# A change to a kernel

A Trainium2 kernel in raw Bass for eight cores. Each change is traced through the code before it is run; then its result is given, and at the end why.

## The inputs

From the reference program:

~~~python
kernel_name = 'mk_xattn_seq_d2_seqx_r4_f3e587'
~~~

The reference program's inputs, by name, type and shape, before any split over the cores:

~~~text
x: float32 [16, 128, 512]
ctx_2048: float32 [16, 128, 512]
mask_1x1xSxS2_fc1: float32 [1, 1, 128, 128]
mask_Bx1xSxS2_ff1: float32 [16, 1, 128, 128]
mask_BxS2_bf1: bool [16, 128]
L0_xattn_ln1_s: float32 [512]
L0_xattn_ln1_b: float32 [512]
L0_xattn_w_qkv: float32 [512, 1536]
L0_xattn_b_qkv: float32 [1536]
L0_xattn_w_ao: float32 [512, 512]
L0_xattn_b_ao: float32 [512]
L0_xattn_ln2_s: float32 [512]
L0_xattn_ln2_b: float32 [512]
L0_xattn_w_q: float32 [512, 512]
L0_xattn_b_q: float32 [512]
L0_xattn_w_kv: float32 [512, 1024]
L0_xattn_b_kv: float32 [1024]
L0_xattn_w_co: float32 [512, 512]
L0_xattn_b_co: float32 [512]
L0_xattn_ln3_s: float32 [512]
L0_xattn_ln3_b: float32 [512]
L0_xattn_w1: float32 [512, 2048]
L0_xattn_b1: float32 [2048]
L0_xattn_w2: float32 [2048, 512]
L0_xattn_b2: float32 [512]
L1_xattn_ln1_w: float32 [512]
L1_xattn_ln1_b: float32 [512]
L1_xattn_q_w: float32 [512, 512]
L1_xattn_q_b: float32 [512]
L1_xattn_k_w: float32 [512, 512]
L1_xattn_k_b: float32 [512]
L1_xattn_v_w: float32 [512, 512]
L1_xattn_v_b: float32 [512]
L1_xattn_cproj_w: float32 [512, 512]
L1_xattn_cproj_b: float32 [512]
L1_xattn_ln2_w: float32 [512]
L1_xattn_ln2_b: float32 [512]
L1_xattn_fc_w: float32 [512, 2048]
L1_xattn_fc_b: float32 [2048]
L1_xattn_proj_w: float32 [2048, 512]
L1_xattn_proj_b: float32 [512]
~~~

## The kernel

This version passes the check below.

~~~python
from contextlib import ExitStack
import numpy as np
import concourse.bass as bass
from concourse import mybir
F32 = mybir.dt.float32
F32R = mybir.dt.float32r
U8 = mybir.dt.uint8
ALU = mybir.AluOpType
ACT = mybir.ActivationFunctionType
P = 128
CORES = 8
BATCH, S, D = 16, 128, 512
NB = BATCH // CORES
TOK = NB * S
NH, HD = 16, 32
KC = D // P
HALF = KC // 2
HJ = P // HD
F = 2048
HC = F // P
TAIL = 4
TILES = NB * KC
EPS = 1e-5
SCALE = float(HD) ** -0.5
NEG = 10000.0
BIG = 3.4028234663852886e38
PACE = {("K", 0): 1, ("K", 1): 2, ("K", 2): 1, ("Q", 0): 1, ("S", 0): 1, ("O", 1): 2, ("Z", 4): 1,
        "V": 2, "H": 2, "F": 1, "G": 2}
EARLY = 4
STAGES = 6
SLOTS = 16
LEAD, LATE_LEAD = 11, 13
LOAD_LAG = 2
KEY_LAG = 1
FIRST_OUT = 4
FIRST_SUM = 5
TURN_LAG = 4
EXP_LAG = 1
SUM_LAG = 2
ALTERNATE = 30
PROBS = 6
S_BANKS, T_BANKS, P_BANKS = 3, 3, 2
QK_RING, H_RING, H_TMP, ROWS_RING, PT_RING = 4, 6, 4, 3, 2
def scores_and_context(a, fillers):
    steps = []
    for i in range(2, TILES + TURN_LAG):
        steps += fillers.get(i, []) + ([("S", a, i)] if i < TILES else [])
        t = i - TURN_LAG
        steps += ([("T", a, t)] if t >= 0 else []) + ([("A", a, t - 1)] if t >= 1 else [])
        steps += [("O", a, 0)] if t == FIRST_OUT else []
    return steps + fillers.get("context", []) + [("A", a, TILES - 1), ("O", a, 1)] + fillers.get("norm", [])
def norm_turn(l):
    return [("Z", l, b) for b in range(NB)]
def mlp(m):
    steps = [("H", m, 0), ("H", m, 1), ("H", m, 2)]
    for i in range(HC - TAIL):
        steps += [("F", m, i), ("H", m, i + 3)]
    return steps + [("H", m, HC - 1)] + [("G", m, b) for b in range(NB)]
SCHEDULE = (
    norm_turn(0) + [("K", 1, 0), ("K", 1, 1)]
    + [("K", 0, 0), ("Q", 0, 0), ("K", 0, 1), ("Q", 0, 1), ("K", 0, 2), ("K", 0, 3), ("S", 0, 0), ("Q", 0, 2),
       ("S", 0, 1), ("Q", 0, 3)]
    + scores_and_context(0, {3: [("V", 0, 0)], 4: [("V", 0, 1)], 6: [("K", 1, 2)], "context": [("K", 1, 3)],
                             "norm": [("V", 1, 0), ("Z", 1, 0), ("Z", 1, 1), ("V", 1, 1)]})
    + [("Q", 1, 0), ("Q", 1, 1), ("S", 1, 0), ("S", 1, 1), ("Q", 1, 2), ("Q", 1, 3)]
    + scores_and_context(1, {"norm": [("V", 2, 0), ("Z", 2, 0), ("Z", 2, 1), ("V", 2, 1)]})
    + mlp(0) + [("K", 2, 0), ("K", 2, 1)] + norm_turn(3) + [("K", 2, 2), ("K", 2, 3)]
    + [("Q", 2, 0), ("Q", 2, 1), ("S", 2, 0), ("S", 2, 1), ("Q", 2, 2), ("Q", 2, 3)]
    + scores_and_context(2, {"norm": [("Z", 4, 0), ("Z", 4, 1)]})
    + mlp(1))
AT = {step: n for n, step in enumerate(SCHEDULE)}
CHUNKS, FIRST_USE, LAST_USE = [], [], []
for _n, (_kind, _a, _i) in enumerate(SCHEDULE):
    _new = ([(_kind, _a, _i)] if _kind in "KQHF" else
            [(_kind, _a, _c) for _c in range(KC)] if _kind in "VO" and ("chunks", _kind, _a) not in AT else
            [("F", _a, HC - TAIL + _c) for _c in range(TAIL)] if _kind == "G" and _i == 0 else [])
    if _kind in "VO":
        AT[("chunks", _kind, _a)] = _n
    CHUNKS += _new
    FIRST_USE += [_n] * len(_new)
    LAST_USE += [AT[_kind, _a, NB - 1] if _kind in "VOG" else _n] * len(_new)
CHUNK = {name: n for n, name in enumerate(CHUNKS)}
def order(kinds):
    return [s for s in SCHEDULE if s[0] in kinds]
P_FILLS = []
for _s in SCHEDULE:
    if _s[0] in "KQVO":
        P_FILLS.append(_s)
    elif _s[0] == "F" and _s[2] == 0:
        P_FILLS += [("G", _s[1], _b) for _b in range(NB)]
S_FILLS = order("HS")
T_FILLS = []
for _s in SCHEDULE:
    if _s[0] == "T":
        T_FILLS.append(_s)
    elif _s[0] == "Z":
        T_FILLS += [(*_s, _half) for _half in range(2)]
QK = order("KQ")
VALUES = order("V")
SUMS = order("OG")
HIDDEN = order("H")
SHARES = order("F")
TILE = [("S", a, i) for a in range(3) for i in range(TILES)]
NORMS = [(l, b) for l in range(5) for b in range(NB)]
ROWS = [("V", 0), ("O", 0), ("V", 1), ("O", 1), ("V", 2), ("G", 0), ("O", 2), ("G", 1)]
ROW_LOADS = {("Z", 1, 0): [("O", 1)], ("Q", 1, 0): [("V", 2)], ("S", 1, 0): [("G", 0)], ("H", 0, 4): [("O", 2)],
             ("Q", 2, 0): [("G", 1)]}
BLOCKS = [("O", 0), ("O", 1), ("G", 0), ("O", 2), ("G", 1)]
VECTORS = [f"{n}{l}" for l in range(5) for n in ("ln_s", "ln_b")] + [f"bk{a}" for a in range(3)] \
    + [f"b1_{m}" for m in range(2)] + [f"bq{a}" for a in range(3)]
COL, N_COLS = {}, 0
for _v in VECTORS:
    COL[_v] = N_COLS
    N_COLS += HC if _v.startswith("b1_") else KC
def nth(order_of, name):
    return order_of.index(name) + 1
def lo_on_pool(n):
    return n % 2 == 1 if n < ALTERNATE else SCHEDULE[SPLIT_AT[n]][0] not in "HF"
def los(n, pool):
    return sum(lo_on_pool(k) == pool for k in range(n + 1))
def plan_splits():
    plan, done = {-1: range(EARLY)}, EARLY
    for s, (kind, a, i) in enumerate(SCHEDULE):
        pace = PACE.get(kind, PACE.get((kind, i if kind == "O" else a), 0))
        used = sum(f <= s for f in FIRST_USE)
        left = next((n for n, last in enumerate(LAST_USE) if last >= s), len(CHUNKS))
        needed = sum(f <= s + 2 for f in FIRST_USE)
        lead = LEAD if s < AT["O", 0, 1] else LATE_LEAD
        upto = min(len(CHUNKS), max(min(used + lead, left + SLOTS, done + pace), needed))
        plan[s] = range(done, max(done, upto))
        done = plan[s].stop
    return plan
SPLITS = plan_splits()
def due_splits(step):
    return SPLITS[step]
SPLIT_AT = {n: s for s in range(-1, len(SCHEDULE)) for n in due_splits(s)}
def due_loads(step):
    def target(s):
        lag = min(LOAD_LAG, s // 6)
        return min(len(CHUNKS), due_splits(s - lag).stop + STAGES) if s >= 0 else STAGES
    return range(target(step - 1) if step >= 0 else 0, target(step))
def softmax_at(step, lag):
    kind, a, i = step
    if kind == "S" and i >= lag:
        return [("S", a, i - lag)]
    if kind == "T" and i + TURN_LAG in range(TILES, TILES + lag):
        return [("S", a, i + TURN_LAG - lag)]
    return []
def build(nc, a, out):
    ctx = ExitStack()
    with ctx:
        def sb(name, shape, dt=F32):
            return ctx.enter_context(nc.sbuf_tensor(name, shape, dt))
        def psum(name):
            return ctx.enter_context(nc.psum_tensor(name, [P, 512], F32))
        def sem(name):
            return ctx.enter_context(nc.semaphore(name))
        w_stage = sb("w_stage", [P, STAGES, D])
        w_hi = sb("w_hi", [P, SLOTS, D], F32R)
        w_lo = sb("w_lo", [P, SLOTS, D], F32R)
        x = sb("x", [P, NB, D])
        z = sb("z", [P, NB, D])
        src_tmp = sb("src_tmp", [P, NB, KC, S])
        src_hi = sb("src_hi", [P, KC, TOK], F32R)
        src_lo = sb("src_lo", [P, KC, TOK], F32R)
        ctx_hi, ctx_lo = src_hi, src_lo
        enc_hi = sb("enc_hi", [P, KC, TOK], F32R)
        enc_lo = sb("enc_lo", [P, KC, TOK], F32R)
        qh_hi = sb("qh_hi", [P, H_RING, TOK], F32R)
        qh_lo = sb("qh_lo", [P, H_RING, TOK], F32R)
        qk_tmp = sb("qk_tmp", [P, QK_RING, TOK])
        k_dense = sb("k_dense", [P, 2, KC, 2, TOK], F32R)
        k_diag = sb("k_diag", [P, KC, 2, NB, HJ * S], F32R)
        v = sb("v", [P, 2, NB, D])
        probs = sb("probs", [P, PROBS, HJ * S])
        probsT = sb("probsT", [P, PT_RING, HJ * S])
        enc_raw = probs[:, 0:2, :].rearrange("p i (c t) -> p (i c) t", t=TOK)
        h_tmp = probs[:, 2:4, :].rearrange("p i (c t) -> p (i c) t", t=TOK)
        mask0 = sb("mask0", [P, S])
        mask0_add = sb("mask0_add", [P, S])
        mask1 = sb("mask1", [P, NB, S])
        mask1_add = sb("mask1_add", [P, NB, S])
        keys = sb("keys", [P, NB, S], U8)
        keys_add = sb("keys_add", [P, NB, S])
        cols = sb("cols", [P, N_COLS])
        rows = sb("rows", [P, ROWS_RING, D])
        ident = sb("ident", [P, P])
        bn = sb("bn", [P, NB, 6])
        stats = sb("stats", [P, NB, 2])
        var_eps = sb("var_eps", [P, NB])
        rstd = sb("rstd", [P, NB])
        minus_half = sb("minus_half", [P, 1])
        mn = sb("mn", [P, len(TILE), HJ])
        sums = sb("sums", [P, len(TILE), HJ])
        rsum = sb("rsum", [P, len(TILE), HJ])
        s_banks = [psum(f"s_bank{i}") for i in range(S_BANKS)]
        t_banks = [psum(f"t_bank{i}") for i in range(T_BANKS)]
        p_banks = [psum(f"p_bank{i}") for i in range(P_BANKS)]
        w_loaded = [sem(f"w_loaded{i}") for i in range(STAGES)]
        x_loaded = [sem(f"x_loaded{b}") for b in range(NB)]
        enc_loaded = sem("enc_loaded")
        cols_loaded = sem("cols_loaded")
        masks_loaded = sem("masks_loaded")
        rows_loaded = [sem(f"rows_loaded{i}") for i in range(ROWS_RING)]
        k_placed = [sem(f"k_placed{c}") for c in range(KC)]
        stored = sem("stored")
        ident_done = sem("ident_done")
        zeros_done = sem("zeros_done")
        cols_scaled = sem("cols_scaled")
        mask_terms = sem("mask_terms")
        w_hi_done = sem("w_hi_done")
        w_lo_dve = sem("w_lo_dve")
        w_lo_pool = sem("w_lo_pool")
        enc_hi_done = sem("enc_hi_done")
        enc_lo_done = sem("enc_lo_done")
        p_full = sem("p_full")
        s_full = sem("s_full")
        h_full = sem("h_full")
        f_used = sem("f_used")
        z_full = sem("z_full")
        t_full = sem("t_full")
        av_full = sem("av_full")
        ln_step = sem("ln_step")
        var_done = sem("var_done")
        rstd_done = sem("rstd_done")
        half_done = sem("half_done")
        z_done = sem("z_done")
        src_act = sem("src_act")
        src_dve = sem("src_dve")
        src_hi_done = sem("src_hi_done")
        src_lo_first = sem("src_lo_first")
        src_lo_last = sem("src_lo_last")
        qk_done = sem("qk_done")
        qk_hi_done = sem("qk_hi_done")
        qk_lo_done = sem("qk_lo_done")
        v_done = sem("v_done")
        masked = sem("masked")
        min_done = sem("min_done")
        exp_done = sem("exp_done")
        rsum_done = sem("rsum_done")
        pt_done = sem("pt_done")
        probs_done = sem("probs_done")
        ctx_hi_done = sem("ctx_hi_done")
        ctx_lo_done = sem("ctx_lo_done")
        res_biased = sem("res_biased")
        sum_done = sem("sum_done")
        h_done = sem("h_done")
        h_hi_done = sem("h_hi_done")
        h_lo_done = sem("h_lo_done")
        def p_bank(fill):
            return p_banks[P_FILLS.index(fill) % P_BANKS]
        def s_bank(fill):
            return s_banks[S_FILLS.index(fill) % S_BANKS]
        def t_bank(fill):
            return t_banks[T_FILLS.index(fill) % T_BANKS]
        def chunk_split(n):
            return (w_lo_pool, los(n, True)) if lo_on_pool(n) else (w_lo_dve, los(n, False))
        def chunk_used(n):
            kind, g, i = CHUNKS[n]
            if kind in "KQ":
                return p_full, nth(P_FILLS, (kind, g, i))
            if kind in "VO":
                return p_full, nth(P_FILLS, (kind, g, NB - 1))
            if kind == "H":
                return h_full, nth(HIDDEN, (kind, g, i))
            if i < HC - TAIL:
                return f_used, nth(SHARES, (kind, g, i))
            return p_full, nth(P_FILLS, ("G", g, NB - 1))
        def p_taken(fill):
            if fill[0] in "KQ":
                return qk_done, nth(QK, fill)
            if fill[0] == "V":
                return v_done, nth(VALUES, fill)
            return sum_done, nth(SUMS, fill)
        def s_taken(fill):
            if fill[0] == "H":
                return h_done, nth(HIDDEN, fill)
            return mask_read(TILE.index(fill))
        def mask_read(t):
            return (masked, t + 1) if t < 2 * TILES else (min_done, HJ * (t + 1))
        def t_taken(fill):
            if fill[0] == "Z":
                return src_taken(*fill[1:])
            return ctx_lo_done, TILES * fill[1] + fill[2] + 1
        def src_taken(l, b, half):
            if b == NB - 1 and half:
                return src_dve, l + 1
            return src_act, (2 * NB - 1) * l + 2 * b + half + 1
        def src_split(l, b):
            return (src_lo_last, l + 1) if b == NB - 1 else (src_lo_first, (NB - 1) * l + b + 1)
        def k_order(g, c):
            return nth(QK, ("K", g, c))
        def batch(b):
            return slice(b * S, (b + 1) * S)
        def block(c):
            return slice(c * P, (c + 1) * P)
        def row_loaded(key):
            k = ROWS.index(key)
            return rows_loaded[k % ROWS_RING], 16 * (k // ROWS_RING + 1)
        def row(key):
            return rows[:, ROWS.index(key) % ROWS_RING, :]
        blk = ctx.enter_context(nc.Block())
        @blk.sync
        def _(sp):
            def load_weights(step):
                for n in due_loads(step):
                    if n >= STAGES:
                        sp.wait_ge(*chunk_split(n - STAGES))
                    sp.dma_start(w_stage[:, n % STAGES, :], a["weights"][n]).then_inc(w_loaded[n % STAGES], 16)
            def load_row(key):
                k = ROWS.index(key)
                if k >= ROWS_RING:
                    old = ROWS[k - ROWS_RING]
                    if old[0] == "V":
                        sp.wait_ge(v_done, nth(VALUES, ("V", old[1], NB - 1)))
                    else:
                        sp.wait_ge(res_biased, NB * nth(BLOCKS, old))
                sp.dma_start(rows[:, k % ROWS_RING, :], a["rows"][k:k + 1, :].to_broadcast([P, D]))\
                    .then_inc(rows_loaded[k % ROWS_RING], 16)
            def place_keys(g, c):
                sp.wait_ge(qk_lo_done, k_order(g, c))
                if g:
                    sp.wait_ge(s_full, TILES * (g - 1) + KC * (NB - 1) + c + 1)
                else:
                    sp.wait_ge(zeros_done, 2)
                for j in range(HJ):
                    part = slice(j * HD, (j + 1) * HD)
                    sp.dma_start(k_diag[part, c, :, :, batch(j)].bitcast(F32),
                                 k_dense[part, g % 2, c, :, :].bitcast(F32).rearrange("p e (b k) -> p e b k", b=NB))\
                        .then_inc(k_placed[c], 16)
            for b in range(NB):
                sp.dma_start(x[:, b, :], a["x"][b]).then_inc(x_loaded[b], 16)
            sp.dma_start(w_stage[:, 0, :], a["weights"][0]).then_inc(w_loaded[0], 16)
            sp.dma_start(enc_raw, a["enc"]).then_inc(enc_loaded, 16)
            sp.dma_start(cols[:], a["cols"]).then_inc(cols_loaded, 16)
            for n in due_loads(-1)[1:]:
                sp.dma_start(w_stage[:, n, :], a["weights"][n]).then_inc(w_loaded[n], 16)
            for key in ROWS[:ROWS_RING]:
                load_row(key)
            key_due = {}
            for g in range(3):
                for c in range(KC):
                    at = max(AT["K", g, c], AT["S", g - 1, KC * (NB - 1) + c] if g else 0)
                    key_due.setdefault(at + KEY_LAG, []).append((g, c))
            for n, step in enumerate(SCHEDULE):
                for g, c in key_due.get(n, []):
                    place_keys(g, c)
                load_weights(n)
                if step == ("K", 1, 0):
                    sp.dma_start(mask0[:], a["mask0"]).then_inc(masks_loaded, 16)
                    sp.dma_start(mask1[:], a["mask1"]).then_inc(masks_loaded, 16)
                    sp.dma_start(keys[:], a["keys"].rearrange("(o b) k -> o b k", o=1).to_broadcast([P, NB, S]))\
                        .then_inc(masks_loaded, 16)
                for key in ROW_LOADS.get(step, []):
                    load_row(key)
            for b in range(NB):
                sp.wait_ge(sum_done, len(SUMS) - NB + b + 1)
                sp.dma_start(out[b], x[:, b, :]).then_inc(stored, 16)
            sp.wait_ge(stored, 16 * NB)
        @blk.tensor
        def _(pe):
            def await_bank(fills, banks, taken, fill):
                n = fills.index(fill)
                if n >= banks:
                    pe.wait_ge(*taken(fills[n - banks]))
            def await_all(signals):
                for signal in signals:
                    pe.wait_ge(*signal)
            def columns(dst, n, hi, lo, lo_ready):
                pe.wait_ge(*chunk_split(n))
                w = n % SLOTS
                for c in range(KC):
                    nc.tensor.matmul(dst, w_hi[:, w, block(c)], hi[:, c, :], start=(c == 0), stop=False)
                for c in range(KC):
                    nc.tensor.matmul(dst, w_lo[:, w, block(c)], hi[:, c, :], start=False, stop=False)
                await_all(lo_ready)
                for c in range(KC):
                    last = nc.tensor.matmul(dst, w_hi[:, w, block(c)], lo[:, c, :], start=False, stop=(c == KC - 1))
                return last
            def rows_product(dst, n, hi, lo, first, final):
                pe.wait_ge(*chunk_split(n))
                w = n % SLOTS
                nc.tensor.matmul(dst, hi, w_hi[:, w, :], start=first, stop=False)
                nc.tensor.matmul(dst, hi, w_lo[:, w, :], start=False, stop=False)
                return nc.tensor.matmul(dst, lo, w_hi[:, w, :], start=False, stop=final)
            def source_of(kind, g):
                if g and kind in "KV":
                    return enc_hi, enc_lo, [(enc_hi_done, KC)], [(enc_lo_done, KC)]
                l = g if kind != "H" else (2, 4)[g]
                l = 3 if kind != "H" and g == 2 else l
                return src_hi, src_lo, [(src_hi_done, NB * (l + 1))], [src_split(l, b) for b in range(NB)]
            def keys_queries(step):
                kind, g, c = step
                hi, lo, hi_ready, lo_ready = source_of(kind, g)
                await_all(hi_ready)
                await_bank(P_FILLS, P_BANKS, p_taken, step)
                columns(p_bank(step)[:, 0:TOK], CHUNK[step], hi, lo, lo_ready).then_inc(p_full, 1)
            def values(step):
                kind, g, b = step
                hi, lo, _, lo_ready = source_of(kind, g)
                await_all(lo_ready)
                await_bank(P_FILLS, P_BANKS, p_taken, step)
                for c in range(KC):
                    last = rows_product(p_bank(step)[:], CHUNK["V", g, c], hi[:, c, batch(b)], lo[:, c, batch(b)],
                                        c == 0, c == KC - 1)
                last.then_inc(p_full, 1)
            def scores(step):
                _, g, i = step
                b, c = divmod(i, KC)
                pe.wait_ge(qk_lo_done, nth(QK, ("Q", g, c)))
                pe.wait_ge(k_placed[c], 16 * HJ * (g + 1))
                await_bank(S_FILLS, S_BANKS, s_taken, step)
                dst = s_bank(step)
                nc.tensor.matmul(dst[:], qh_hi[:, c, batch(b)], k_diag[:, c, 0, b, :], start=True, stop=False)
                nc.tensor.matmul(dst[:], qh_lo[:, c, batch(b)], k_diag[:, c, 0, b, :], start=False, stop=False)
                nc.tensor.matmul(dst[:], qh_hi[:, c, batch(b)], k_diag[:, c, 1, b, :], start=False, stop=True)\
                    .then_inc(s_full, 1)
            def turn(step):
                _, g, i = step
                t = TILES * g + i
                pe.wait_ge(probs_done, t + 1)
                await_bank(T_FILLS, T_BANKS, t_taken, step)
                for j in range(HJ):
                    last = nc.tensor.transpose(t_bank(step)[:, batch(j)], probs[:, t % PROBS, batch(j)], ident[:])
                last.then_inc(t_full, 1)
            def contexts(step):
                _, g, i = step
                b, c = divmod(i, KC)
                t = TILES * g + i
                pe.wait_ge(v_done, nth(VALUES, ("V", g, b)))
                pe.wait_ge(pt_done, t + 1)
                dst = t_bank(("T", g, i))
                for j in range(HJ):
                    h = HJ * c + j
                    last = nc.tensor.matmul(dst[j * HD:(j + 1) * HD, 0:S], v[:, g % 2, b, h * HD:(h + 1) * HD],
                                            probsT[:, t % PT_RING, batch(j)], start=True, stop=True)
                last.then_inc(av_full, 1)
            def project(step):
                _, g, b = step
                await_bank(P_FILLS, P_BANKS, p_taken, step)
                for c in range(KC):
                    pe.wait_ge(ctx_lo_done, TILES * g + KC * b + c + 1)
                    last = rows_product(p_bank(step)[:], CHUNK["O", g, c], ctx_hi[:, c, batch(b)],
                                        ctx_lo[:, c, batch(b)], c == 0, c == KC - 1)
                last.then_inc(p_full, 1)
            def norm(step):
                _, l, b = step
                pe.wait_ge(z_done, nth(NORMS, (l, b)))
                for half in range(2):
                    await_bank(T_FILLS, T_BANKS, t_taken, (*step, half))
                    for c in range(HALF):
                        last = nc.tensor.transpose(t_bank((*step, half))[:, block(c)], z[:, b, block(HALF * half + c)],
                                                   ident[:])
                    last.then_inc(z_full, 1)
            def hidden(step):
                _, m, i = step
                hi, lo, hi_ready, lo_ready = source_of("H", m)
                await_all(hi_ready)
                await_bank(S_FILLS, S_BANKS, s_taken, step)
                columns(s_bank(step)[:, 0:TOK], CHUNK[step], hi, lo, lo_ready).then_inc(h_full, 1)
            def share(m, i, b):
                r = i % H_RING
                pe.wait_ge(h_lo_done, nth(HIDDEN, ("H", m, i)))
                return rows_product(p_bank(("G", m, b))[:], CHUNK["F", m, i], qh_hi[:, r, batch(b)],
                                    qh_lo[:, r, batch(b)], i == 0, i == HC - 1)
            def shares(step):
                _, m, i = step
                for b in range(NB):
                    if i == 0:
                        await_bank(P_FILLS, P_BANKS, p_taken, ("G", m, b))
                    last = share(m, i, b)
                last.then_inc(f_used, 1)
            def last_shares(step):
                _, m, b = step
                for i in range(HC - TAIL, HC):
                    last = share(m, i, b)
                last.then_inc(p_full, 1)
            pe.wait_ge(ident_done, 2)
            doing = {"K": keys_queries, "Q": keys_queries, "V": values, "S": scores, "T": turn, "A": contexts,
                     "O": project, "Z": norm, "H": hidden, "F": shares, "G": last_shares}
            for step in SCHEDULE:
                doing[step[0]](step)
        @blk.scalar
        def _(act):
            def round_weights(step):
                for n in due_splits(step):
                    act.wait_ge(w_loaded[n % STAGES], 16 * (n // STAGES + 1))
                    if n >= SLOTS:
                        act.wait_ge(*chunk_used(n - SLOTS))
                    nc.scalar.activation(w_hi[:, n % SLOTS, :], w_stage[:, n % STAGES, :], ACT.Copy)\
                        .then_inc(w_hi_done, 1)
            def keys_queries(step):
                kind, g, c = step
                n = QK.index(step)
                act.wait_ge(p_full, nth(P_FILLS, step))
                if n >= QK_RING:
                    act.wait_ge(qk_lo_done, n - QK_RING + 1)
                at = COL[f"b{kind.lower()}{g}"] + c
                nc.scalar.activation(qk_tmp[:, n % QK_RING, :], p_bank(step)[:, 0:TOK], ACT.Identity,
                                     bias=cols[:, at:at + 1], scale=(-SCALE if kind == "Q" else 1.0))\
                    .then_inc(qk_done, 1)
            def exps(step):
                _, g, i = step
                t = TILES * g + i
                for j in range(HJ):
                    act.wait_ge(min_done, HJ * t + j + 1)
                    part = probs[:, t % PROBS, batch(j)]
                    e = nc.scalar.activation(part, part, ACT.Exp, bias=mn[:, t, j:j + 1], scale=-1.0,
                                             accum_out=sums[:, t, j:j + 1])
                e.then_inc(exp_done, 1)
            def turned(step):
                _, g, i = step
                t = TILES * g + i
                act.wait_ge(t_full, t + 1)
                if t >= PT_RING:
                    act.wait_ge(av_full, t - PT_RING + 1)
                nc.scalar.activation(probsT[:, t % PT_RING, :], t_bank(step)[:], ACT.Copy).then_inc(pt_done, 1)
            def norm(step):
                _, l, b = step
                if l:
                    act.wait_ge(*src_split(l - 1, b))
                for half in range(2 if b < NB - 1 else 1):
                    act.wait_ge(z_full, 2 * NORMS.index((l, b)) + half + 1)
                    for c in range(HALF * half, HALF * (half + 1)):
                        s, o = COL[f"ln_s{l}"] + c, COL[f"ln_b{l}"] + c
                        last = nc.scalar.activation(src_tmp[:, b, c, :], t_bank((*step, half))[:, block(c % HALF)],
                                                    ACT.Identity, bias=cols[:, o:o + 1], scale=cols[:, s:s + 1])
                    last.then_inc(src_act, 1)
            def hidden(step):
                _, m, i = step
                n = HIDDEN.index(step)
                act.wait_ge(h_full, n + 1)
                if n >= H_TMP:
                    act.wait_ge(h_lo_done, n - H_TMP + 1)
                at = COL[f"b1_{m}"] + i
                nc.scalar.activation(h_tmp[:, n % H_TMP, :], s_bank(step)[:, 0:TOK], ACT.Gelu_apprx_tanh,
                                     bias=cols[:, at:at + 1]).then_inc(h_done, 1)
            act.wait_ge(enc_loaded, 16)
            for c in range(KC):
                nc.scalar.activation(enc_hi[:, c, :], enc_raw[:, c, :], ACT.Copy).then_inc(enc_hi_done, 1)
            round_weights(-1)
            act.wait_ge(cols_scaled, 1)
            doing = {"K": keys_queries, "Q": keys_queries, "T": turned, "Z": norm, "H": hidden}
            for n, step in enumerate(SCHEDULE):
                for tile in softmax_at(step, EXP_LAG):
                    exps(tile)
                if step[0] in doing:
                    doing[step[0]](step)
                round_weights(n)
        @blk.vector
        def _(dve):
            ln_steps = 2
            normed = set()
            def statistics(l, batches):
                done = ln_steps * NORMS.index((l, batches[0]))
                for b in batches:
                    if l:
                        dve.wait_ge(sum_done, nth(SUMS, (*BLOCKS[l - 1], b)))
                    else:
                        dve.wait_ge(x_loaded[b], 16)
                    nc.vector.bn_stats(bn[:, b, :], x[:, b, :]).then_inc(ln_step, 1)
                done += len(batches)
                for n, b in enumerate(batches):
                    dve.wait_ge(ln_step, done - len(batches) + n + 1)
                    nc.vector.bn_aggr(stats[:, b, :], bn[:, b, :]).then_inc(ln_step, 1)
                done += len(batches)
                for n, b in enumerate(batches):
                    dve.wait_ge(ln_step, done - len(batches) + n + 1)
                    nc.vector.tensor_scalar(var_eps[:, b:b + 1], stats[:, b, 1:2], EPS, None, ALU.add)\
                        .then_inc(var_done, 1)
            def normalised(l, b):
                dve.wait_ge(rstd_done, nth(NORMS, (l, b)))
                if l:
                    dve.wait_ge(z_full, 2 * nth(NORMS, (l - 1, b)))
                nc.vector.tensor_scalar(z[:, b, :], x[:, b, :], stats[:, b, 0:1], rstd[:, b:b + 1], ALU.subtract,
                                        ALU.mult).then_inc(z_done, 1)
            def split_weights(step):
                for n in due_splits(step):
                    if not lo_on_pool(n):
                        dve.wait_ge(w_hi_done, n + 1)
                        nc.vector.tensor_tensor(w_lo[:, n % SLOTS, :], w_stage[:, n % STAGES, :],
                                                w_hi[:, n % SLOTS, :].bitcast(F32), ALU.subtract).then_inc(w_lo_dve, 1)
            def keys_queries(step):
                kind, g, c = step
                n = QK.index(step)
                dve.wait_ge(qk_done, n + 1)
                hi, lo = (qh_hi[:, c, :], qh_lo[:, c, :]) if kind == "Q" else (k_dense[:, g % 2, c, 0, :],
                                                                              k_dense[:, g % 2, c, 1, :])
                nc.vector.tensor_copy(hi, qk_tmp[:, n % QK_RING, :]).then_inc(qk_hi_done, 1)
                dve.wait_ge(qk_hi_done, n + 1)
                nc.vector.tensor_tensor(lo, qk_tmp[:, n % QK_RING, :], hi.bitcast(F32), ALU.subtract)\
                    .then_inc(qk_lo_done, 1)
            def values(step):
                _, g, b = step
                dve.wait_ge(p_full, nth(P_FILLS, step))
                dve.wait_ge(*row_loaded(("V", g)))
                nc.vector.tensor_tensor(v[:, g % 2, b, :], p_bank(step)[:], row(("V", g)), ALU.add).then_inc(v_done, 1)
            def masked_scores(step):
                _, g, i = step
                b = i // KC
                t = TILES * g + i
                tile = probs[:, t % PROBS, :]
                src = s_bank(step)
                add = (mask0_add[:], mask1_add[:, b, :], keys_add[:, b, :])[g]
                dve.wait_ge(s_full, t + 1)
                if t >= PROBS:
                    dve.wait_ge(t_full, t - PROBS + 1)
                if g < 2:
                    mult = (mask0[:], mask1[:, b, :])[g]
                    nc.vector.tensor_tensor(
                        tile.rearrange("p (j k) -> p j k", j=HJ), src[:].rearrange("p (j k) -> p j k", j=HJ),
                        mult.unsqueeze(1).to_broadcast([P, HJ, S]), ALU.mult).then_inc(masked, 1)
                    dve.wait_ge(masked, t + 1)
                for j in range(HJ):
                    nc.vector.tensor_tensor_reduce(
                        out=tile[:, batch(j)], in0=(tile if g < 2 else src)[:, batch(j)], in1=add, scale=1.0,
                        scalar=BIG, op0=ALU.add, op1=ALU.min, accum_out=mn[:, t, j:j + 1]).then_inc(min_done, 1)
            def reciprocals(step):
                _, g, i = step
                t = TILES * g + i
                dve.wait_ge(exp_done, t + 1)
                nc.vector.reciprocal(rsum[:, t, :], sums[:, t, :]).then_inc(rsum_done, 1)
            def contexts(step):
                _, g, i = step
                b, c = divmod(i, KC)
                bank = t_bank(("T", g, i))
                dve.wait_ge(av_full, TILES * g + i + 1)
                nc.vector.tensor_copy(ctx_hi[:, c, batch(b)], bank[:, 0:S]).then_inc(ctx_hi_done, 1)
                dve.wait_ge(ctx_hi_done, TILES * g + i + 1)
                nc.vector.tensor_tensor(ctx_lo[:, c, batch(b)], bank[:, 0:S], ctx_hi[:, c, batch(b)].bitcast(F32),
                                        ALU.subtract).then_inc(ctx_lo_done, 1)
            def residual(step):
                kind, g, b = step
                dve.wait_ge(p_full, nth(P_FILLS, step))
                l = BLOCKS.index((kind, g))
                dve.wait_ge(res_biased, NB * l + b + 1)
                nc.vector.tensor_tensor(x[:, b, :], p_bank(step)[:], x[:, b, :], ALU.add).then_inc(sum_done, 1)
                if l + 1 < len(BLOCKS):
                    statistics(l + 1, [b])
            def next_norm(step):
                kind, g, b = step
                l = BLOCKS.index((kind, g)) + 1
                if l < len(BLOCKS):
                    if b == NB - 1 and AT["Z", l, 0] == AT[step] + 1:
                        norm(("Z", l, 0))
                        normed.add(("Z", l, 0))
                    normalised(l, b)
            def norm(step):
                if step in normed:
                    return
                _, l, b = step
                if b == NB - 1:
                    dve.wait_ge(z_full, 2 * nth(NORMS, (l, b)))
                    if l:
                        dve.wait_ge(*src_split(l - 1, b))
                    for c in range(HALF, KC):
                        s, o = COL[f"ln_s{l}"] + c, COL[f"ln_b{l}"] + c
                        last = nc.vector.tensor_scalar(src_tmp[:, b, c, :], t_bank((*step, 1))[:, block(c % HALF)],
                                                       cols[:, s:s + 1], cols[:, o:o + 1], ALU.mult, ALU.add)
                    last.then_inc(src_dve, 1)
                for half in range(2):
                    dve.wait_ge(*src_taken(l, b, half))
                nc.vector.tensor_copy(src_hi[:, :, batch(b)], src_tmp[:, b, :, :]).then_inc(src_hi_done, 1)
                if b == NB - 1:
                    dve.wait_ge(src_hi_done, nth(NORMS, (l, b)))
                    nc.vector.tensor_tensor(src_lo[:, :, batch(b)], src_tmp[:, b, :, :],
                                            src_hi[:, :, batch(b)].bitcast(F32), ALU.subtract).then_inc(src_lo_last, 1)
            def hidden(step):
                _, m, i = step
                n = HIDDEN.index(step)
                dve.wait_ge(h_done, n + 1)
                if i >= H_RING:
                    dve.wait_ge(f_used, nth(SHARES, ("F", m, i - H_RING)))
                nc.vector.tensor_copy(qh_hi[:, i % H_RING, :], h_tmp[:, n % H_TMP, :]).then_inc(h_hi_done, 1)
                dve.wait_ge(h_hi_done, n + 1)
                nc.vector.tensor_tensor(qh_lo[:, i % H_RING, :], h_tmp[:, n % H_TMP, :],
                                        qh_hi[:, i % H_RING, :].bitcast(F32), ALU.subtract).then_inc(h_lo_done, 1)
            nc.vector.memset(k_diag[:, 0, :, :, :].bitcast(F32), 0.0).then_inc(zeros_done, 1)
            statistics(0, range(NB))
            for c in range(KC):
                dve.wait_ge(enc_hi_done, c + 1)
                nc.vector.tensor_tensor(enc_lo[:, c, :], enc_raw[:, c, :], enc_hi[:, c, :].bitcast(F32),
                                        ALU.subtract).then_inc(enc_lo_done, 1)
                if c == 0:
                    for b in range(NB):
                        normalised(0, b)
            dve.wait_ge(cols_loaded, 16)
            q_cols = cols[:, COL["bq0"]:N_COLS]
            nc.vector.tensor_scalar(q_cols, q_cols, -SCALE, None, ALU.mult).then_inc(cols_scaled, 1)
            split_weights(-1)
            doing = {"K": keys_queries, "Q": keys_queries, "V": values, "S": masked_scores, "A": contexts,
                     "O": residual, "G": residual, "Z": norm, "H": hidden}
            for n, step in enumerate(SCHEDULE):
                if step == ("S", 0, 0):
                    dve.wait_ge(masks_loaded, 48)
                    for dst, src, by in ((mask0_add, mask0, NEG), (mask1_add, mask1, NEG), (keys_add, keys, BIG)):
                        nc.vector.tensor_scalar(dst[:], src[:], -by, by, ALU.mult, ALU.add).then_inc(mask_terms, 1)
                    dve.wait_ge(mask_terms, 3)
                if step[0] in doing and not (step[0] == "O" and step[2] == 0):
                    doing[step[0]](step)
                if step[0] == "G" or step[0] == "O" and step[2]:
                    next_norm(step)
                if step[0] == "A" and step[2] == FIRST_SUM:
                    residual(("O", step[1], 0))
                if step[0] == "A" and step[2] == TILES - 1:
                    next_norm(("O", step[1], 0))
                for tile in softmax_at(step, SUM_LAG):
                    reciprocals(tile)
                if n:
                    split_weights(n - 1)
        @blk.gpsimd
        def _(pool):
            def split_weights(step):
                for n in due_splits(step):
                    if lo_on_pool(n):
                        pool.wait_ge(w_hi_done, n + 1)
                        nc.gpsimd.tensor_tensor(w_lo[:, n % SLOTS, :], w_stage[:, n % STAGES, :],
                                                w_hi[:, n % SLOTS, :].bitcast(F32), ALU.subtract)\
                            .then_inc(w_lo_pool, 1)
            def normalise(step):
                _, g, i = step
                t = TILES * g + i
                pool.wait_ge(rsum_done, t + 1)
                tile = probs[:, t % PROBS, :].rearrange("p (j k) -> p j k", j=HJ)
                nc.gpsimd.tensor_tensor(tile, tile, rsum[:, t, :].unsqueeze(2).to_broadcast([P, HJ, S]),
                                        ALU.mult).then_inc(probs_done, 1)
            def norm(step):
                _, l, b = step
                if b < NB - 1:
                    pool.wait_ge(src_hi_done, nth(NORMS, (l, b)))
                    nc.gpsimd.tensor_tensor(src_lo[:, :, batch(b)], src_tmp[:, b, :, :],
                                            src_hi[:, :, batch(b)].bitcast(F32), ALU.subtract).then_inc(src_lo_first, 1)
            def root(l, b):
                pool.wait_ge(var_done, nth(NORMS, (l, b)))
                nc.gpsimd.tensor_tensor(rstd[:, b:b + 1], var_eps[:, b:b + 1], minus_half[:], ALU.pow)\
                    .then_inc(rstd_done, 1)
            def add_bias(l, b):
                pool.wait_ge(z_done, nth(NORMS, (l, b)))
                pool.wait_ge(*row_loaded(BLOCKS[l]))
                nc.gpsimd.tensor_tensor(x[:, b, :], x[:, b, :], row(BLOCKS[l]), ALU.add).then_inc(res_biased, 1)
            nc.gpsimd.memset(minus_half[:], -0.5).then_inc(half_done, 1)
            nc.gpsimd.memset(ident[:], 0.0).then_inc(ident_done, 1)
            pool.wait_ge(ident_done, 1)
            nc.gpsimd.affine_select(out=ident[:], in_=ident[:], compare_op=ALU.not_equal, fill=1.0, base=0,
                                    pattern=[[-1, P]], channel_multiplier=1).then_inc(ident_done, 1)
            for c in range(1, KC):
                last = nc.gpsimd.memset(k_diag[:, c, :, :, :].bitcast(F32), 0.0)
                if c == KC - 2:
                    pool.wait_ge(half_done, 1)
                    for b in range(NB):
                        root(0, b)
            last.then_inc(zeros_done, 1)
            split_weights(-1)
            biased_at = {("Q", 0, 3): 0, ("Q", 1, 1): 1, ("H", 0, 2): 2, ("Q", 2, 1): 3, ("H", 1, 2): 4}
            for n, step in enumerate(SCHEDULE):
                if step[0] == "Z":
                    norm(step)
                for tile in softmax_at(step, SUM_LAG):
                    normalise(tile)
                if n:
                    split_weights(n - 1)
                if step[0] == "A" and step[2] == FIRST_SUM:
                    root(BLOCKS.index(("O", step[1])) + 1, 0)
                if step[0] == "O" and step[2] or step[0] == "G" and step[1] == 0:
                    root(BLOCKS.index((step[0], step[1])) + 1, step[2])
                if step in biased_at:
                    for b in range(NB):
                        add_bias(biased_at[step], b)
L0, L1 = "L0_xattn_", "L1_xattn_"
COLUMN_WEIGHTS = {("Q", 0): (L0 + "w_qkv", 0), ("K", 0): (L0 + "w_qkv", D), ("Q", 1): (L0 + "w_q", 0),
                  ("K", 1): (L0 + "w_kv", 0), ("Q", 2): (L1 + "q_w", 0), ("K", 2): (L1 + "k_w", 0),
                  ("H", 0): (L0 + "w1", 0), ("H", 1): (L1 + "fc_w", 0)}
ROW_WEIGHTS = {("V", 0): (L0 + "w_qkv", 2 * D), ("O", 0): (L0 + "w_ao", 0), ("V", 1): (L0 + "w_kv", D),
               ("O", 1): (L0 + "w_co", 0), ("V", 2): (L1 + "v_w", 0), ("O", 2): (L1 + "cproj_w", 0),
               ("F", 0): (L0 + "w2", 0), ("F", 1): (L1 + "proj_w", 0)}
ROW_BIASES = {("V", 0): (L0 + "b_qkv", 2 * D), ("O", 0): (L0 + "b_ao", 0), ("V", 1): (L0 + "b_kv", D),
              ("O", 1): (L0 + "b_co", 0), ("V", 2): (L1 + "v_b", 0), ("G", 0): (L0 + "b2", 0),
              ("O", 2): (L1 + "cproj_b", 0), ("G", 1): (L1 + "proj_b", 0)}
COLUMN_VECTORS = {
    "ln_s0": (L0 + "ln1_s", 0), "ln_b0": (L0 + "ln1_b", 0), "ln_s1": (L0 + "ln2_s", 0), "ln_b1": (L0 + "ln2_b", 0),
    "ln_s2": (L0 + "ln3_s", 0), "ln_b2": (L0 + "ln3_b", 0), "ln_s3": (L1 + "ln1_w", 0), "ln_b3": (L1 + "ln1_b", 0),
    "ln_s4": (L1 + "ln2_w", 0), "ln_b4": (L1 + "ln2_b", 0), "bk0": (L0 + "b_qkv", D), "bk1": (L0 + "b_kv", 0),
    "bk2": (L1 + "k_b", 0), "b1_0": (L0 + "b1", 0), "b1_1": (L1 + "fc_b", 0), "bq0": (L0 + "b_qkv", 0),
    "bq1": (L0 + "b_q", 0), "bq2": (L1 + "q_b", 0)}
def lay_out_weights(inputs):
    parts = []
    for kind, g, i in CHUNKS:
        if (kind, g) in COLUMN_WEIGHTS:
            name, at = COLUMN_WEIGHTS[kind, g]
            w = inputs[name][:, at + i * P:at + (i + 1) * P]
            parts.append(w.reshape(KC, P, P).transpose(1, 0, 2).reshape(P, D))
        else:
            name, at = ROW_WEIGHTS[kind, g]
            parts.append(inputs[name][i * P:(i + 1) * P, at:at + D])
    return np.ascontiguousarray(np.stack(parts))
def lay_out_columns(inputs):
    parts = []
    for key in VECTORS:
        name, at = COLUMN_VECTORS[key]
        n = P * (HC if key.startswith("b1_") else KC)
        parts.append(inputs[name][at:at + n].reshape(-1, P).T)
    return np.ascontiguousarray(np.concatenate(parts, axis=1))
def kernel(**inputs):
    import concourse.bacc as _bacc
    from concourse.bass_utils import run_bass_kernel_spmd as _run
    inputs = {k: np.asarray(val) for k, val in inputs.items()}
    shared = {
        "weights": lay_out_weights(inputs),
        "cols": lay_out_columns(inputs),
        "rows": np.ascontiguousarray(np.stack([inputs[ROW_BIASES[k][0]][ROW_BIASES[k][1]:ROW_BIASES[k][1] + D]
                                               for k in ROWS])),
        "mask0": np.ascontiguousarray(inputs["mask_1x1xSxS2_fc1"][0, 0]),
    }
    cores = []
    for c in range(CORES):
        mine = slice(c * NB, (c + 1) * NB)
        cores.append(dict(
            shared,
            x=np.ascontiguousarray(inputs["x"][mine]),
            enc=np.ascontiguousarray(inputs["ctx_2048"][mine].reshape(TOK, KC, P).transpose(2, 1, 0)),
            mask1=np.ascontiguousarray(inputs["mask_Bx1xSxS2_ff1"][mine, 0].transpose(1, 0, 2)),
            keys=np.ascontiguousarray(inputs["mask_BxS2_bf1"][mine]).view(np.uint8)))
    nc = _bacc.Bacc("TRN2", target_bir_lowering=False, num_devices=CORES)
    args = {name: nc.dram_tensor(f"in_{name}", arr.shape, mybir.dt.from_np(arr.dtype), kind="ExternalInput").ap()
            for name, arr in cores[0].items()}
    out = nc.dram_tensor("out_0", (NB, S, D), F32, kind="ExternalOutput").ap()
    build(nc, args, out)
    r = _run(nc, [{f"in_{name}": arr for name, arr in core.items()} for core in cores], core_ids=list(range(CORES)))
    return np.concatenate([r.results[c]["out_0"] for c in range(CORES)], axis=0)
~~~

## The check

Each version is built for the chip and then run in the instruction-level simulator with its race detector on. The run must end, and the outputs must be finite and agree with the reference within bounds. A version can fail by a data race, a semaphore race, a deadlock, NaN or inf, wrong values, a read of memory that it has not written, or a refusal by the build. The simulator fills memory that was never written with NaN and refuses most reads of bytes that still belong to an earlier tile.

## Change 1, to the kernel above

~~~diff
--- before.py
+++ after.py
@@ -102,12 +102,12 @@
 SHARES = order("F")
 TILE = [("S", a, i) for a in range(3) for i in range(TILES)]
 NORMS = [(l, b) for l in range(5) for b in range(NB)]
-ROWS = [("V", 0), ("O", 0), ("V", 1), ("O", 1), ("V", 2), ("G", 0), ("O", 2), ("G", 1)]
-ROW_LOADS = {("Z", 1, 0): [("O", 1)], ("Q", 1, 0): [("V", 2)], ("S", 1, 0): [("G", 0)], ("H", 0, 4): [("O", 2)],
+ROWS = [("O", 0), ("O", 1), ("G", 0), ("O", 2), ("G", 1)]
+ROW_LOADS = {("K", 0, 0): [("O", 0)], ("Z", 1, 0): [("O", 1)], ("S", 1, 0): [("G", 0)], ("H", 0, 4): [("O", 2)],
              ("Q", 2, 0): [("G", 1)]}
 BLOCKS = [("O", 0), ("O", 1), ("G", 0), ("O", 2), ("G", 1)]
 VECTORS = [f"{n}{l}" for l in range(5) for n in ("ln_s", "ln_b")] + [f"bk{a}" for a in range(3)] \
-    + [f"b1_{m}" for m in range(2)] + [f"bq{a}" for a in range(3)]
+    + [f"bv{a}" for a in range(3)] + [f"b1_{m}" for m in range(2)] + [f"bq{a}" for a in range(3)]
 COL, N_COLS = {}, 0
 for _v in VECTORS:
     COL[_v] = N_COLS
@@ -311,10 +311,7 @@
                 k = ROWS.index(key)
                 if k >= ROWS_RING:
                     old = ROWS[k - ROWS_RING]
-                    if old[0] == "V":
-                        sp.wait_ge(v_done, nth(VALUES, ("V", old[1], NB - 1)))
-                    else:
-                        sp.wait_ge(res_biased, NB * nth(BLOCKS, old))
+                    sp.wait_ge(res_biased, NB * nth(BLOCKS, old))
                 sp.dma_start(rows[:, k % ROWS_RING, :], a["rows"][k:k + 1, :].to_broadcast([P, D]))\
                     .then_inc(rows_loaded[k % ROWS_RING], 16)
             def place_keys(g, c):
@@ -335,8 +332,6 @@
             sp.dma_start(cols[:], a["cols"]).then_inc(cols_loaded, 16)
             for n in due_loads(-1)[1:]:
                 sp.dma_start(w_stage[:, n, :], a["weights"][n]).then_inc(w_loaded[n], 16)
-            for key in ROWS[:ROWS_RING]:
-                load_row(key)
             key_due = {}
             for g in range(3):
                 for c in range(KC):
@@ -499,6 +494,10 @@
                 nc.scalar.activation(qk_tmp[:, n % QK_RING, :], p_bank(step)[:, 0:TOK], ACT.Identity,
                                      bias=cols[:, at:at + 1], scale=(-SCALE if kind == "Q" else 1.0))\
                     .then_inc(qk_done, 1)
+            def values(step):
+                _, g, b = step
+                act.wait_ge(p_full, nth(P_FILLS, step))
+                nc.scalar.activation(v[:, g % 2, b, :], p_bank(step)[:], ACT.Copy).then_inc(v_done, 1)
             def exps(step):
                 _, g, i = step
                 t = TILES * g + i
@@ -540,7 +539,7 @@
                 nc.scalar.activation(enc_hi[:, c, :], enc_raw[:, c, :], ACT.Copy).then_inc(enc_hi_done, 1)
             round_weights(-1)
             act.wait_ge(cols_scaled, 1)
-            doing = {"K": keys_queries, "Q": keys_queries, "T": turned, "Z": norm, "H": hidden}
+            doing = {"K": keys_queries, "Q": keys_queries, "V": values, "T": turned, "Z": norm, "H": hidden}
             for n, step in enumerate(SCHEDULE):
                 for tile in softmax_at(step, EXP_LAG):
                     exps(tile)
@@ -590,11 +589,6 @@
                 dve.wait_ge(qk_hi_done, n + 1)
                 nc.vector.tensor_tensor(lo, qk_tmp[:, n % QK_RING, :], hi.bitcast(F32), ALU.subtract)\
                     .then_inc(qk_lo_done, 1)
-            def values(step):
-                _, g, b = step
-                dve.wait_ge(p_full, nth(P_FILLS, step))
-                dve.wait_ge(*row_loaded(("V", g)))
-                nc.vector.tensor_tensor(v[:, g % 2, b, :], p_bank(step)[:], row(("V", g)), ALU.add).then_inc(v_done, 1)
             def masked_scores(step):
                 _, g, i = step
                 b = i // KC
@@ -625,10 +619,13 @@
                 b, c = divmod(i, KC)
                 bank = t_bank(("T", g, i))
                 dve.wait_ge(av_full, TILES * g + i + 1)
-                nc.vector.tensor_copy(ctx_hi[:, c, batch(b)], bank[:, 0:S]).then_inc(ctx_hi_done, 1)
+                bias = cols[:, COL[f"bv{g}"] + c:COL[f"bv{g}"] + c + 1]
+                nc.vector.tensor_scalar(ctx_hi[:, c, batch(b)], bank[:, 0:S], bias, None, ALU.add)\
+                    .then_inc(ctx_hi_done, 1)
                 dve.wait_ge(ctx_hi_done, TILES * g + i + 1)
-                nc.vector.tensor_tensor(ctx_lo[:, c, batch(b)], bank[:, 0:S], ctx_hi[:, c, batch(b)].bitcast(F32),
-                                        ALU.subtract).then_inc(ctx_lo_done, 1)
+                nc.vector.scalar_tensor_tensor(ctx_lo[:, c, batch(b)], bank[:, 0:S], bias,
+                                               ctx_hi[:, c, batch(b)].bitcast(F32), ALU.add, ALU.subtract)\
+                    .then_inc(ctx_lo_done, 1)
             def residual(step):
                 kind, g, b = step
                 dve.wait_ge(p_full, nth(P_FILLS, step))
@@ -688,7 +685,7 @@
             q_cols = cols[:, COL["bq0"]:N_COLS]
             nc.vector.tensor_scalar(q_cols, q_cols, -SCALE, None, ALU.mult).then_inc(cols_scaled, 1)
             split_weights(-1)
-            doing = {"K": keys_queries, "Q": keys_queries, "V": values, "S": masked_scores, "A": contexts,
+            doing = {"K": keys_queries, "Q": keys_queries, "S": masked_scores, "A": contexts,
                      "O": residual, "G": residual, "Z": norm, "H": hidden}
             for n, step in enumerate(SCHEDULE):
                 if step == ("S", 0, 0):
@@ -773,14 +770,13 @@
 ROW_WEIGHTS = {("V", 0): (L0 + "w_qkv", 2 * D), ("O", 0): (L0 + "w_ao", 0), ("V", 1): (L0 + "w_kv", D),
                ("O", 1): (L0 + "w_co", 0), ("V", 2): (L1 + "v_w", 0), ("O", 2): (L1 + "cproj_w", 0),
                ("F", 0): (L0 + "w2", 0), ("F", 1): (L1 + "proj_w", 0)}
-ROW_BIASES = {("V", 0): (L0 + "b_qkv", 2 * D), ("O", 0): (L0 + "b_ao", 0), ("V", 1): (L0 + "b_kv", D),
-              ("O", 1): (L0 + "b_co", 0), ("V", 2): (L1 + "v_b", 0), ("G", 0): (L0 + "b2", 0),
+ROW_BIASES = {("O", 0): (L0 + "b_ao", 0), ("O", 1): (L0 + "b_co", 0), ("G", 0): (L0 + "b2", 0),
               ("O", 2): (L1 + "cproj_b", 0), ("G", 1): (L1 + "proj_b", 0)}
 COLUMN_VECTORS = {
     "ln_s0": (L0 + "ln1_s", 0), "ln_b0": (L0 + "ln1_b", 0), "ln_s1": (L0 + "ln2_s", 0), "ln_b1": (L0 + "ln2_b", 0),
     "ln_s2": (L0 + "ln3_s", 0), "ln_b2": (L0 + "ln3_b", 0), "ln_s3": (L1 + "ln1_w", 0), "ln_b3": (L1 + "ln1_b", 0),
     "ln_s4": (L1 + "ln2_w", 0), "ln_b4": (L1 + "ln2_b", 0), "bk0": (L0 + "b_qkv", D), "bk1": (L0 + "b_kv", 0),
-    "bk2": (L1 + "k_b", 0), "b1_0": (L0 + "b1", 0), "b1_1": (L1 + "fc_b", 0), "bq0": (L0 + "b_qkv", 0),
+    "bk2": (L1 + "k_b", 0), "bv0": (L0 + "b_qkv", 2 * D), "bv1": (L0 + "b_kv", D), "bv2": (L1 + "v_b", 0), "b1_0": (L0 + "b1", 0), "b1_1": (L1 + "fc_b", 0), "bq0": (L0 + "b_qkv", 0),
     "bq1": (L0 + "b_q", 0), "bq2": (L1 + "q_b", 0)}
 def lay_out_weights(inputs):
     parts = []
~~~

### Trace

1. The hunks, in order.
 - `ROWS` shrinks from 8 to 5 entries. `ROW_LOADS` gains `("K",0,0)` and drops the `("V",2)` load. `VECTORS` gains `bv0..bv2` (12 columns).
 - `load_row` loses its `v_done` branch, and the three prologue row loads go.
 - ACT gains `values`, writing `v` from `p_bank` and incrementing `v_done`. The DVE `values`, with its waits on `p_full` and `row_loaded`, goes.
 - DVE `contexts` adds a bias: `tensor_scalar` for `ctx_hi`, `scalar_tensor_tensor` for `ctx_lo`.
 - The `doing` tables change. The host tables `ROW_BIASES` and `COLUMN_VECTORS` change.

2. Row ring. The indices are O0=0, O1=1, G0=2, O2=3, G1=4, with slots 0,1,2,0,1. Loads 0 to 2 need no release. O2 is loaded at `("H",0,4)` after `res_biased >= NB*nth(BLOCKS,("O",0))` = 2, and G1 at `("Q",2,0)` after `res_biased >= 4`. Pool increments `res_biased` from the very instructions that read the slot, in block order, so those values mean both batches of the old row have been read. Reader waits: O0 is `rows_loaded[0] >= 16`, O1 `rows_loaded[1] >= 16`, G0 `rows_loaded[2] >= 16`, O2 `rows_loaded[0] >= 32`, G1 `rows_loaded[1] >= 32`. The second DMA on each semaphore is issued after the first was consumed, so no two are in flight on one semaphore.

3. Are rows loaded before Pool needs them, without SP stalling? Pool adds bias at Q(0,3), Q(1,1), H(0,2), Q(2,1), H(1,2). The loads stand at K(0,0), Z(1,0), S(1,0), H(0,4), Q(2,0), all earlier in schedule order. O2 waits on biasing done at Q(0,3), and G1 on biasing done at Q(1,1). Neither points forward. No surviving caller asks `row(("V",g))`, since that function was removed, so `ROWS.index` finds every key.

4. Column layout. The counts are 40 for norms, 12 for bk, 12 for bv, 32 for b1, 12 for bq, so `N_COLS` = 108. `bv0` starts at 52 and `bq0` at 96. `q_cols = cols[:, COL["bq0"]:N_COLS]` still covers only the query biases, so the `-SCALE` multiply does not touch bv. `lay_out_columns` gives KC columns per bv from slices at 2D, D and 0 of the same arrays that the removed row entries used. DVE reads bv after its own `cols_loaded` wait of 16.

5. SBUF in bytes per partition. Weights 77824; x and z 8192; src_tmp 4096; src 8192; enc 8192; qh 12288; qk_tmp 4096; k_dense 16384; k_diag 32768; v 8192; probs 12288; probsT 4096; masks 4352; cols 432; rows 6144; ident 512; small statistics 84; mn, sums and rsum 1152. The sum is 209284 against about 208 KiB usable. It fits, with growth of 48 bytes.

6. Does moving the bias after the context keep the maths? Pool multiplies `probs` by `rsum` before PE's `turn`, so each row sums to 1 and probs·(V+b) = probs·V + b. Output partition j*32+d of chunk c is channel 128c+32j+d, which is where `.reshape(-1, P).T` puts bv in column c, partition 32j+d. A wholly masked row is also divided by its own sum. Rounding changes only at fp32 level.

7. Operands. The ACT copy reads a full fp32 bank, [128,512], and writes fp32 SBUF. `scalar_tensor_tensor` takes one PSUM tensor, one SBUF tensor and a [P,1] SBUF scalar, computing (bank + bias) − hi. The Trainium skill's PSUM page permits one tensor input from PSUM and exempts pointer scalars. Both SBUF inputs start at partition 0, so the quadrant hang does not arise. The wait on `ctx_hi_done` stays between the writer and this reader.

8. Who orders `v`? PE reads after `v_done >= nth(VALUES, ("V",g,b))`. Only ACT now increments it, in schedule order V00,V01,V10,V11,V20,V21, reaching 1 to 6. Overwrite: V(2,*) writes `v[:,0]`, last read by A(0,0..7). Before that ACT has run `turned` for tiles 8 to 15, whose last wait is `av_full >= 15-2+1` = 14, beyond the 8 of attention 0. V(1,*) writes the other half for the first time. The old DVE order is therefore replaced by a direct wait.

9. Banks. `P_FILLS` begins K10,K11,K00,Q00,K01,Q01,K02,K03,Q02,Q03,V00,V01,K12,O00,K13,O01,V10,V11. PE refills V00's bank with K12 only after `v_done >= 1`, and V01's with O00 after `v_done >= 2`. O01 goes into O00's bank only after DVE's `sum_done`. V10 takes K13's bank after ACT's `qk_done`, and V11 takes O01's after `sum_done`. ACT reads after `p_full` and its completion releases the bank, so two engines do not meet in one bank.

10. Does the new ACT wait close a cycle? `plan_splits` makes `needed` cover `f <= s + 2`, so after step n−1 ACT has rounded every chunk first used by n+1. DVE and Pool, lagging by one, have the lo parts for step n before its work. At V00 PE needs S(0,2) done and Q(0,2) taken, neither dependent on later ACT work. At V10 PE needs K13 taken and chunks V1. DVE can be in `next_norm` after O(0,1), but that needs only Pool's `rstd_done` and an old `z_full`, and Z(1,0) is not pulled forward because V10 sits between. At V11 PE first does Z(1,1), needing `z_done` and banks that ACT and DVE free at Z(1,0) or earlier tiles, then `sum_done` of O01. V21 repeats this, and so does V20, except that it takes the bank of O10, after `sum_done`. All edges point backwards.

11. Removed DVE waits: did something else lean on them? `ctx_hi` aliases `src_hi`, which PE reads in V(0,0) and V(0,1). DVE's first overwrite, A(0,0), waits `av_full >= 1`, produced by PE after both V steps; the TensorE page says matmuls complete in order. Later norm writes wait on `src_act`, behind `z_full`. `k_dense`, `probs` and `qh` have waits of their own on `s_full`, `t_full`, `f_used` or `p_full`. The removed row wait guarded only the row slot.

12. Weighing up. No fault came out of the trace. The riskiest new access is ACT overwriting `v[:,0]` at V(2,0), closed by `act.wait_ge(av_full, t - PT_RING + 1)` together with `p_full`. Remaining doubt lies in the builder's argument order for `scalar_tensor_tensor`, which the printed code does not settle. The forecast is a pass.

Verdict before the run: it passes the check (chance of passing: 91 in 100).

### Result

The version passed the check. It also gave the right result on a Trainium2 chip.

## Why change 1 passed

A near version deadlocked:

~~~text
DeadlockException: Deadlock detected!
simulate(): machine quiescent with 18 timeline(s) still parked — deadlock:
  core 0 I-124: parked on SemWait { wait: SyncWait { sync_type: semaphore, id: 125, ant_name: Some("w_lo_pool"), wait_mode: sem_ge_imm, wait_value: Some(9), wait_reg: None }, receive_overhead_ns: 0 }
  core 0 I-2487: parked on SemWait { wait: SyncWait { sync_type: semaphore, id: 105, ant_name: Some("w_loaded5"), wait_mode: sem_ge_imm, wait_value: Some(64), wait_reg: None }, receive_overhead_ns: 4 }
[cut]
~~~

From that version to this one:

~~~diff
--- before.py
+++ after.py
@@ -104,5 +104,5 @@
 NORMS = [(l, b) for l in range(5) for b in range(NB)]
 ROWS = [("O", 0), ("O", 1), ("G", 0), ("O", 2), ("G", 1)]
-ROW_LOADS = {("V", 0, 0): [("O", 0)], ("Z", 1, 0): [("O", 1)], ("S", 1, 0): [("G", 0)], ("H", 0, 4): [("O", 2)],
+ROW_LOADS = {("K", 0, 0): [("O", 0)], ("Z", 1, 0): [("O", 1)], ("S", 1, 0): [("G", 0)], ("H", 0, 4): [("O", 2)],
              ("Q", 2, 0): [("G", 1)]}
 BLOCKS = [("O", 0), ("O", 1), ("G", 0), ("O", 2), ("G", 1)]
~~~

The place where this could most easily have broken is the first bias row. Pool's queue is in order, and `add_bias(0, b)` at `("Q", 0, 3)` (step 13) waits on `rows_loaded[0]`. The old kernel loaded that row before the schedule loop. The changed kernel relies on `("K", 0, 0): [("O", 0)]` (step 4). Before that load, SP's weight loads reach at most chunk 14 and so wait for splits only up to chunk 8. Pool's share of these ends with chunk 7, issued at its step 4, well before it can block.

With `("V", 0, 0)` (step 15), SP calls `load_weights(n)` first. Chunk 23 is due there, and it waits for `chunk_split(17)`. The odd numbers up to 17 give `w_lo_pool` 9, the first parked wait in the message. `due_splits(13)` holds chunk 17, and Pool runs it at step 14, after the bias at step 13. So Pool waits for a row that SP issues only after Pool's later split. The wait `w_loaded5` 64 is 16·4, chunk 23, likely ACT's in `round_weights`, starved by SP. Pool's own parked line is cut from the message.

The deciding rule comes from the code: an in-order queue must not put a load behind a wait that needs its consumer's later work.

The trace in hindsight. The forecast was right; Step 3 is the closest to the deciding place. It compared the row loads with Pool's biases in schedule order and checked only the `res_biased` releases. It did not count the `chunk_split` waits that SP passes before each row load; at `("K", 0, 0)` they need Pool's split of chunk 7 at most, so the close holds. Step 10 looked for a cycle through ACT, DVE and PE, not through SP's row load and Pool. The recounts agree: 209284 bytes, 108 columns, `av_full` 14, and the order of `P_FILLS`. The result settles step 12's doubt about the argument order of `scalar_tensor_tensor`, on the simulator and on the chip.

To carry over. When a DMA is moved later in an in-order issuing queue, list every wait issued before it, those in the same step included, and check that none needs work which the DMA's consumer queues behind its own wait for that data.
